# A change to a kernel

A Trainium2 kernel in raw Bass. Each change is traced through the code before it is run; then its result is given, and at the end why.

## The inputs

From the reference program:

~~~python
kernel_name = 'mk_adaln_ffn_d1_seqx_r2_c54201'
_drawn_inputs = setup_inputs
def setup_inputs(seed: int=0):
    np.random.seed(seed)
    _w = jnp.asarray
    def _rec_inputs():
        import jax
        import jax.numpy as jnp
        _rk = jax.random.key(seed)
        x = -0.000125 + 0.9999 * jax.random.normal(jax.random.fold_in(_rk, 1), (8, 512, 1024), jnp.float32)
        _lenS = 512 - jax.random.randint(jax.random.fold_in(_rk, 7), (8,), 0, max(1, 512 // 4) + 1, jnp.int32)
        _lenS2 = 512 - jax.random.randint(jax.random.fold_in(_rk, 8), (8,), 0, max(1, 512 // 4) + 1, jnp.int32)
        cond_2048 = 0.000782532 + 0.100527 * jax.random.normal(jax.random.fold_in(_rk, 11), (8, 1024), jnp.float32)
        return (x, cond_2048)
    x, cond_2048 = _rec_inputs()
    def _L0_cond_setup():
        import jax, jax.numpy as jnp
        import numpy as np
        key = jax.random.key(seed)
        k1, k2, k3 = jax.random.split(key, 3)
        B, L, D, K = (4, 2048, 1024, 4)
        x = jax.random.normal(k1, (B, L, D), dtype=jnp.float32)
        w = jax.random.normal(k2, (K, 1, D), dtype=jnp.float32) * 0.1
        b = jax.random.normal(k3, (D,), dtype=jnp.float32) * 0.1
        return {'x': x, 'w': w, 'b': b}
    _L0_cond_all = _L0_cond_setup()
    _L0_cond_in = {k: v for k, v in _L0_cond_all.items() if k in ('b',)}
    del _L0_cond_all
    def _L0_ffn_setup():
        import jax, jax.numpy as jnp
        import numpy as np
        B, S, H, E = (2, 2048, 1024, 8)
        key = jax.random.key(seed)
        k1, k2, k3 = jax.random.split(key, 3)
        x = jax.random.normal(k1, (B, S, H), dtype=jnp.float32)
        w_router = jax.random.normal(k2, (E, H), dtype=jnp.float32) * (1.0 / np.sqrt(H))
        w_experts = jax.random.normal(k3, (E, H, H), dtype=jnp.float32) * (1.0 / np.sqrt(H))
        return {'x': x, 'w_router': w_router, 'w_experts': w_experts}
    _L0_ffn_all = _L0_ffn_setup()
    _L0_ffn_in = {k: v for k, v in _L0_ffn_all.items() if k in ('w_router', 'w_experts')}
    del _L0_ffn_all
    return {'x': x, 'cond_2048': cond_2048, 'L0_cond_b': _L0_cond_in['b'], 'L0_ffn_w_router': _L0_ffn_in['w_router'], 'L0_ffn_w_experts': _L0_ffn_in['w_experts']}
def setup_inputs(seed=0):
    import zlib
    import numpy as np
    out = dict(_drawn_inputs(seed))
    spreads = {}
    factors = {}
    for name, (base, spread) in spreads.items():
        noise = np.random.default_rng([zlib.crc32(name.encode()), seed]).standard_normal(out[name].shape)
        drawn = base * np.exp(spread * noise) if base else spread * noise
        out[name] = jnp.asarray(drawn.astype(out[name].dtype))
    for name, factor in factors.items():
        out[name] = (out[name] * factor).astype(out[name].dtype)
    return out
~~~

## The kernel

This version passes the check below. Lines that stand in the diff are not repeated here, as marked.

~~~python
from contextlib import ExitStack
import numpy as np
import concourse.bass as bass
from concourse import mybir
ALU = mybir.AluOpType
# ... lines 6 to 11 stand in the diff
P = 128
BATCH, SEQ, H, TAPS, EXPERTS = 8, 512, 1024, 8, 8
# ... lines 14 to 31 stand in the diff
C_TILE = C_SLOT + SLOTS
C_ROW = C_TILE + TILES
C_SPLIT = C_ROW + 1
N_CONST = C_SPLIT + TILES
def shape_constants():
    c = np.zeros((P, N_CONST), np.float32)
    c[:, C_IDENT:C_IDENT + P] = np.eye(P)
    c[:, C_BEFORE:C_BEFORE + P] = np.triu(np.ones((P, P)), 1)
    c[:, C_ONES:C_ONES + P] = 1.0
    c[:, C_IOTA:C_IOTA + P] = np.arange(P)
    c[:, C_FIRST:C_FIRST + EXPERTS] = EXPERTS - np.arange(EXPERTS)
    c[:, C_SLOT:C_SLOT + SLOTS] = np.arange(SLOTS)
    c[:, C_TILE:C_TILE + TILES] = np.arange(TILES) + 1
    c[:, C_ROW] = np.arange(P)
# ... lines 46 to 62 stand in the diff
        def sb(name, shape, dt=F32):
            return ctx.enter_context(nc.sbuf_tensor(name, shape, dt))
# ... lines 65 to 81 stand in the diff
        chosen = sb("chosen", [P, TILES, EXPERTS])
        scan = sb("scan", [P, 2, TILES, EXPERTS])
        small = sb("small", [P, 6, EXPERTS])
        many = sb("many", [P, EXPERTS, TILES])
        pos = sb("pos", [P, TILES])
        pos_i = sb("pos_i", [P, 3, TILES], I32)
# ... lines 88 to 116 stand in the diff
        turned = sem("turned")
        turn_copied = sem("turn_copied")
        logit_done = sem("logit_done")
        y_out = [sem(f"y_out{n}") for n in range(2)]
        route_step = sem("route_step")
        chosen_ready = sem("chosen_ready")
        ranked = sem("ranked")
        hot_ready = sem("hot_ready")
# ... lines 125 to 215 stand in the diff
                for k in range(RING):
# ... lines 217 to 241 stand in the diff
                ins.then_inc(route_step, 1)
                dve.wait_ge(route_step, steps[0])
            def per_token(a):
# ... lines 245 to 251 stand in the diff
            step(nc.vector.tensor_tensor(pick[:, :, :], pick[:, :, :], per_tile(cst[:, C_FIRST:C_FIRST + EXPERTS]), ALU.mult))
            step(nc.vector.tensor_reduce(top[:, :], pick[:, :, :], AX.X, ALU.max))
            step(nc.vector.tensor_scalar(top[:, :], top[:, :], 1.0, None, ALU.max))
            nc.vector.tensor_tensor(chosen[:, :, :], per_token(top[:, :]), per_tile(cst[:, C_FIRST:C_FIRST + EXPERTS]),
# ... lines 256 to 263 stand in the diff
                step(nc.vector.tensor_tensor(scan[:, 1 - src, d:], scan[:, src, d:], scan[:, src, :TILES - d], ALU.add))
                src, d = 1 - src, 2 * d
            count = scan[:, src, TILES - 1]
# ... lines 267 to 286 stand in the diff
            step(nc.vector.tensor_reduce(pos[:, :], pick[:, :, :], AX.X, ALU.add))
            step(nc.vector.tensor_copy(pos_i[:, 0, :], pos[:, :]))
            step(nc.vector.tensor_scalar(pos_i[:, 1, :], pos_i[:, 0, :], P - 1, None, ALU.bitwise_and))
            step(nc.vector.tensor_scalar(pos_i[:, 2, :], pos_i[:, 0, :], 7, None, ALU.logical_shift_right))
            step(nc.vector.tensor_tensor(row_hot, pos_i[:, 1, :].unsqueeze(2).to_broadcast([P, TILES, P]),
                                         cst[:, C_IOTA:C_IOTA + P].unsqueeze(1).to_broadcast([P, TILES, P]), ALU.is_equal))
            step(nc.vector.tensor_tensor(slot_eq, pos_i[:, 2, :].unsqueeze(2).to_broadcast([P, TILES, SLOTS]),
                                         cst[:, C_SLOT:C_SLOT + SLOTS].unsqueeze(1).to_broadcast([P, TILES, SLOTS]),
                                         ALU.is_equal))
            nc.vector.tensor_scalar(slot_hot[:, :, 0:SLOTS], slot_eq, cst[:, C_ROW:C_ROW + 1], None, ALU.mult
                                    ).then_inc(hot_ready, 1)
# ... lines 298 to 308 stand in the diff
            step(nc.vector.scalar_tensor_tensor(out=ids[:, 3, :], in0=ids[:, 1, :], scalar=float(P), in1=ids[:, 0, :],
# ... lines 310 to 367 stand in the diff
                mm = nc.tensor.matmul(ids_ps, row_hot[:, t, :], slot_hot[:, t, :], start=(t == 0), stop=(t == TILES - 1))
# ... lines 369 to 398 stand in the diff
                gemm(0, k, True)
            with pe.Fori(1, ROUNDS - 1) as i:
                for k in range(RING):
                    turn(i + (k + 1) // RING, (k + 1) % RING, False)
                    gemm(i, k, False)
            for k in range(RING):
                if k + 1 < RING:
                    turn(ROUNDS - 1, k + 1, False)
                gemm(ROUNDS - 1, k, False)
        @block.gpsimd
# ... lines 409 to 422 stand in the diff
                at = bass.IndirectOffsetOnAxis(ap=idx[:, k:k + 1].bitcast(U32), axis=0)
                nc.gpsimd.indirect_dma_start(y_row[:, k, :], None, y_dram, at, bounds_check=last_token,
                                             oob_is_err=False).then_inc(y_got[k], 16)
                nc.gpsimd.indirect_dma_start(x_row[:, k, :], None, x_rows, at, bounds_check=last_token,
                                             oob_is_err=False).then_inc(x_got[k], 16)
            def scatter(i, k):
                pool.wait_ge(res_done, i * RING + k + 1)
                pool.sem_inc(scatter_issued, 1)
                at = bass.IndirectOffsetOnAxis(ap=idx[:, k:k + 1].bitcast(U32), axis=0)
# ... lines 432 to 444 stand in the diff
                scatter(i - 1, 1)
                gather(i, 1, False)
                scatter(i - 1, 2)
                gather(i, 2, False)
                scatter(i, 0)
            scatter(ROUNDS - 1, 1)
            scatter(ROUNDS - 1, 2)
            for k in range(RING):
                pool.wait_ge(row_out[k], 16 * ROUNDS)
def kernel(x, cond_2048, L0_cond_b, L0_ffn_w_router, L0_ffn_w_experts):
    import numpy as _np
    import concourse.bacc as _bacc
    from concourse import mybir as _mybir
# ... lines 458 to 464 stand in the diff
        "router": _np.asarray(L0_ffn_w_router).reshape(EXPERTS, HC, P).transpose(2, 1, 0),
        "experts": _np.asarray(L0_ffn_w_experts).reshape(EXPERTS, H, HC, P).transpose(0, 3, 2, 1),
        "consts": shape_constants(),
    }
    arrays = {k: _np.ascontiguousarray(v) for k, v in arrays.items()}
    nc = _bacc.Bacc("TRN2", target_bir_lowering=False, num_devices=1)
    args = [nc.dram_tensor(k, v.shape, _mybir.dt.from_np(v.dtype), kind="ExternalInput").ap() for k, v in arrays.items()]
    out = nc.dram_tensor("out", (TOKENS, H), _mybir.dt.float32, kind="ExternalOutput").ap()
    build(nc, *args, out)
    r = _run(nc, [arrays], core_ids=[0])
    return r.results[0]["out"].reshape(BATCH, SEQ, H)
~~~

## The check

Each version is built for the chip and then run in the instruction-level simulator with its race detector on. The run must end, and the outputs must be finite and agree with the reference within bounds. A version can fail by a data race, a semaphore race, a deadlock, NaN or inf, wrong values, a read of memory that it has not written, or a refusal by the build. The simulator fills memory that was never written with NaN and refuses most reads of bytes that still belong to an earlier tile.

## Change 1, to the kernel above

~~~diff
--- before.py
+++ after.py
@@ -6,6 +6,7 @@
 ACT = mybir.ActivationFunctionType
 AX = mybir.AxisListType
 F32 = mybir.dt.float32
+F32R = mybir.dt.float32r
 BF16 = mybir.dt.bfloat16
 I32 = mybir.dt.int32
 U32 = mybir.dt.uint32
@@ -14,18 +15,27 @@
 TOKENS = BATCH * SEQ
 HC = H // P
 TILES = TOKENS // P
-TPB = SEQ // P
 PAD = TAPS - 1
 HALF = 512
+GROUP = 2
+GROUPS = BATCH // GROUP
+TPG = GROUP * SEQ // P
 SLOTS = (TOKENS + EXPERTS * (P - 1)) // P
 RING = 3
 ROUNDS = SLOTS // RING
 assert ROUNDS * RING == SLOTS
+HI, LO = 0, 1
 WBUFS = 2
-PE_TAPS = [list(range(3 if c % 2 == 0 else 2)) for c in range(HC)]
-DVE_TAPS = [[k for k in range(TAPS) if k not in PE_TAPS[c]] for c in range(HC)]
-N_DIAG = max(len(t) for t in PE_TAPS)
-CONV_BANKS = 3
+RAW = 4
+W_SIZE = 2 * HC * H
+PE_COUNT = [4, 0, 0, 4, 4, 0, 2, 4]
+PE_TAPS = [list(range(n)) for n in PE_COUNT]
+ACT_TAP = TAPS - 1
+DVE_TAPS = [[k for k in range(TAPS) if k >= n and (n or k != ACT_TAP)] for n in PE_COUNT]
+PE_CHUNKS = [c for c in range(HC) if PE_COUNT[c]]
+N_PE = len(PE_CHUNKS)
+DIAG = {ck: n for n, ck in enumerate((c, k) for c in range(HC) for k in PE_TAPS[c])}
+LAG = 4
 C_IDENT, C_BEFORE, C_ONES, C_IOTA = 0, P, 2 * P, 3 * P
 C_FIRST = 4 * P
 C_SLOT = C_FIRST + EXPERTS
@@ -46,17 +56,18 @@
     c[:, C_SPLIT:C_SPLIT + TILES] = P * np.arange(TILES)
     return c
 def dve_schedule():
+    lanes = [[(c, k) for c in range(n, HC, 2) for k in DVE_TAPS[c]] for n in range(2)]
     order, last, done = [], {}, {}
-    for c in range(0, HC, 2):
-        for n in range(max(len(DVE_TAPS[c]), len(DVE_TAPS[c + 1]))):
-            for cc in (c, c + 1):
-                if n < len(DVE_TAPS[cc]):
-                    order.append((cc, DVE_TAPS[cc][n], last.get(cc)))
-                    last[cc] = len(order) - 1
-                    done[cc] = len(order)
+    for n in range(max(map(len, lanes))):
+        for lane in lanes:
+            if n < len(lane):
+                c, k = lane[n]
+                order.append((c, k, last.get(c)))
+                last[c] = len(order) - 1
+                done[c] = len(order)
     return order, done
 DVE_ORDER, DVE_DONE = dve_schedule()
-DVE_PER_BATCH = len(DVE_ORDER)
+DVE_PER_GROUP = len(DVE_ORDER)
 def build(nc, x_t, x_rows, conv_w, conv_b, router, experts, consts, out):
     ctx = ExitStack()
     with ctx:
@@ -65,17 +76,26 @@
         def sem(name):
             return ctx.enter_context(nc.semaphore(name))
         y_dram = nc.dram_tensor("y_dram", [TOKENS, H], F32, kind="Internal").ap()
+        x_size, y_size = HC * GROUP * (PAD + SEQ), HC * GROUP * SEQ
+        w_at = -(-nc.sbuf_base // 32) * 32
+        w_all = sb("w_all", [P, max(WBUFS * W_SIZE, (WBUFS - 1) * W_SIZE + x_size + y_size)], F32R)
+        assert nc.sbuf_base >= w_at + 4 * WBUFS * W_SIZE
+        conv_at = w_at + 4 * (WBUFS - 1) * W_SIZE
+        x_sb = nc.alloc_sbuf_tensor_at("x_sb", [P, HC, GROUP, PAD + SEQ], F32, offset=conv_at)
+        y_t = nc.alloc_sbuf_tensor_at("y_t", [P, HC, GROUP, SEQ], F32, offset=conv_at + 4 * x_size)
+        w_raw = sb("w_raw", [P, RAW, H])
+        rows = sb("rows", [P, 2 * RING, H])
+        y_row, x_row = rows[:, 0:RING, :], rows[:, RING:2 * RING, :]
+        stage = [rows[:, 2 * n:2 * n + 2, :].rearrange("p a n -> p (a n)").rearrange("p (j n) -> p j n", j=TPG)
+                 for n in range(2)]
+        ys_at = -(-nc.sbuf_base // 32) * 32
+        ys = sb("ys", [P, 2, RING, HC, P], F32R)
+        assert len(DIAG) * P <= 2 * RING * HC * P and nc.sbuf_base >= ys_at + 4 * 2 * RING * HC * P
+        diag = nc.alloc_sbuf_tensor_at("diag", [P, len(DIAG), P], F32, offset=ys_at)
         cst = sb("cst", [P, N_CONST])
         taps = sb("taps", [P, HC, TAPS])
         bias = sb("bias", [P, HC])
         wr = sb("wr", [P, HC, EXPERTS])
-        diag = sb("diag", [P, HC, N_DIAG, P])
-        x_sb = sb("x_sb", [P, 2, HC, PAD + SEQ])
-        y_t = sb("y_t", [P, 2, HC, SEQ])
-        y_row = sb("y_row", [P, RING, H])
-        x_row = sb("x_row", [P, RING, H])
-        ys_t = sb("ys_t", [P, RING, HC, P])
-        w_sb = sb("w_sb", [P, WBUFS, HC, H])
         logits = sb("logits", [P, TILES, EXPERTS])
         top = sb("top", [P, TILES])
         pick = sb("pick", [P, TILES, EXPERTS])
@@ -88,29 +108,31 @@
         slot_cmp = sb("slot_cmp", [P, SLOTS, EXPERTS])
         slot_f = sb("slot_f", [P, SLOTS])
         slot_expert = sb("slot_expert", [P, SLOTS], I32)
-        slot_end = sb("slot_end", [P, EXPERTS], I32)
+        slot_first = sb("slot_first", [P, SLOTS], I32)
         ids = sb("ids", [P, 4, SLOTS])
         ids_i = sb("ids_i", [P, SLOTS], I32)
         idx = sb("idx", [P, RING], I32)
+        w_sb = w_all[:, 0:WBUFS * W_SIZE]
         ident = cst[:, C_IDENT:C_IDENT + P]
-        x_flat = x_sb[:, :, :, :].rearrange("p a c s -> p (a c s)")
+        x_flat = x_sb[:, :, :, :].rearrange("p c b s -> p (c b s)")
         nA, nB = TILES * P // 2, TILES * SLOTS
         row_hot = x_flat[:, 0:nA].bitcast(BF16).rearrange("p (t r) -> p t r", t=TILES)
         slot_hot = x_flat[:, nA:nA + nB].bitcast(BF16).rearrange("p (t s) -> p t s", t=TILES)
         slot_eq = x_flat[:, nA + nB:nA + 2 * nB].rearrange("p (t s) -> p t s", t=TILES)
         ps = ctx.enter_context(nc.psum_tensor("ps", [P, 8, HALF], F32))
-        conv_ps = [ps[:, n, :] for n in range(CONV_BANKS)]
-        logit_ps = ps[:, 3, 0:TILES * EXPERTS].rearrange("p (t e) -> p t e", t=TILES)
-        rank_ps = ps[:, 4, 0:TILES * EXPERTS].rearrange("p (t e) -> p t e", t=TILES)
-        total_ps = ps[:, 5, 0:TILES * EXPERTS].rearrange("p (t e) -> p t e", t=TILES)
-        ids_ps = ps[:, 3, 0:2 * SLOTS]
+        conv_ps = [ps[:, 2 * n:2 * n + 2, :] for n in range(2)]
+        logit_ps = ps[:, 4, 0:TILES * EXPERTS].rearrange("p (t e) -> p t e", t=TILES)
+        rank_ps = ps[:, 0, 0:TILES * EXPERTS].rearrange("p (t e) -> p t e", t=TILES)
+        total_ps = ps[:, 1, 0:TILES * EXPERTS].rearrange("p (t e) -> p t e", t=TILES)
+        ids_ps = ps[:, 2, 0:2 * SLOTS]
         turn_ps = [ps[:, 6 + h, :] for h in range(2)]
+        turn_both = ps[:, 6:8, :].rearrange("p a n -> p (a n)")
         out_ps = [ps[:, 2 * k:2 * k + 2, :].rearrange("p a n -> p (a n)") for k in range(RING)]
         const_in = sem("const_in")
         diag_ready = sem("diag_ready")
         pads_zero = sem("pads_zero")
         rows_zero = sem("rows_zero")
-        x_in = [sem(f"x_in{n}") for n in range(2)]
+        x_in = [sem(f"x_in{c}") for c in range(HC)]
         conv_mm = sem("conv_mm")
         conv_seed = sem("conv_seed")
         taps_done = sem("taps_done")
@@ -125,91 +147,113 @@
         ids_done = sem("ids_done")
         slots_ready = sem("slots_ready")
         ids_ready = sem("ids_ready")
-        w_in = [sem(f"w_in{n}") for n in range(WBUFS)]
-        w_ready = sem("w_ready")
+        raw_in = [sem(f"raw_in{n}") for n in range(RAW)]
+        w_hi = sem("w_hi")
+        w_split = sem("w_split")
         idx_ready = sem("idx_ready")
         gather_issued = sem("gather_issued")
         scatter_issued = sem("scatter_issued")
         y_got = [sem(f"y_got{n}") for n in range(RING)]
         x_got = [sem(f"x_got{n}") for n in range(RING)]
         ys_turned = sem("ys_turned")
-        ys_ready = sem("ys_ready")
+        ys_hi = sem("ys_hi")
+        ys_lo = sem("ys_lo")
         gemm_done = sem("gemm_done")
         res_done = sem("res_done")
         row_out = [sem(f"row_out{n}") for n in range(RING)]
         block = ctx.enter_context(nc.Block())
-        PAIRS = BATCH // 2
+        def pe_units(g, c):
+            return g * N_PE + sum(m <= c for m in PE_CHUNKS)
         @block.sync
         def _(sp):
-            for dst, src in ((cst[:, :], consts), (taps[:, :, :], conv_w), (bias[:, :], conv_b),
-                             (wr[:, :, :], router)):
+            def load_x(g, c):
+                src = x_t[g, c] if isinstance(g, int) else x_t[bass.ds(g, 1), c].rearrange("g p b s -> (g p) b s")
+                sp.dma_start(x_sb[:, c, :, PAD:], src).then_inc(x_in[c], 16)
+            def load_raw(e, c, first):
+                if not first:
+                    sp.wait_ge(w_split, e * HC + (c + 1 - RAW))
+                src = (experts[e, :, c, :] if isinstance(e, int)
+                       else experts[bass.ds(e, 1), :, c, :].rearrange("e p f -> (e p) f"))
+                sp.dma_start(w_raw[:, c % RAW, :], src).then_inc(raw_in[c % RAW], 16)
+            def store_y(g, m):
+                sp.wait_ge(turn_copied, (g * HC + 2 * m + 2) * 2)
+                sp.dma_start(y_dram[bass.ds(g * (TPG * P), TPG * P), 2 * m * P:(2 * m + 2) * P]
+                             .rearrange("(j p) n -> p j n", p=P), stage[m % 2]).then_inc(y_out[m % 2], 16)
+            for dst, src in ((cst[:, :], consts), (taps[:, :, :], conv_w)):
                 sp.dma_start(dst, src).then_inc(const_in, 16)
-            def load_x(b, n):
-                sp.dma_start(x_sb[:, n, :, PAD:], x_t[bass.ds(b, 1)].rearrange("b p c s -> (b p) c s")
-                             if not isinstance(b, int) else x_t[b]).then_inc(x_in[n], 16)
-            def store_y(b, n):
-                for j in range(TPB):
-                    sp.wait_ge(turn_copied, (b * TPB + j + 1) * 2)
-                    sp.dma_start(y_dram[bass.ds((b * TPB + j) * P, P), :], y_row[:, j % 2, :]).then_inc(y_out[j % 2], 16)
             load_x(0, 0)
-            load_x(1, 1)
-            for e in range(WBUFS):
-                sp.dma_start(w_sb[:, e], experts[e]).then_inc(w_in[e], 16)
-            with sp.Fori(0, PAIRS - 1) as i:
-                for n in range(2):
-                    sp.wait_ge(taps_done, (i * 2 + n + 1) * DVE_PER_BATCH)
-                    load_x(i * 2 + n + 2, n)
-                    store_y(i * 2 + n, n)
-            for n in range(2):
-                store_y(BATCH - 2 + n, n)
-            for e in range(WBUFS):
-                sp.wait_ge(w_in[e], 16)
-                sp.sem_inc(w_ready, 1)
-            sp.wait_ge(slots_ready, 1)
-            with sp.Fori(1, EXPERTS // WBUFS) as i:
-                for n in range(WBUFS):
-                    end = sp.value_load(slot_end[0:1, bass.ds(i * WBUFS + n - WBUFS, 1)], min_val=0, max_val=SLOTS)
-                    sp.wait_ge(gemm_done, end)
-                    sp.dma_start(w_sb[:, n], experts[bass.ds(i * WBUFS + n, 1)].rearrange("e p c f -> (e p) c f")
-                                 ).then_inc(w_in[n], 16)
-                    sp.wait_ge(w_in[n], (i + 1) * 16)
-                    sp.sem_inc(w_ready, 1)
+            for dst, src in ((bias[:, :], conv_b), (wr[:, :, :], router)):
+                sp.dma_start(dst, src).then_inc(const_in, 16)
+            for c in range(1, HC):
+                load_x(0, c)
+            for c in range(RAW):
+                load_raw(0, c, True)
+            with sp.Fori(0, GROUPS - 1) as g:
+                for c in range(HC):
+                    sp.wait_ge(taps_done, g * DVE_PER_GROUP + DVE_DONE[c])
+                    load_x(g + 1, c)
+                    if c % 2 == 1 and c > 2:
+                        store_y(g, (c - 3) // 2)
+                store_y(g, HC // 2 - 1)
+            for m in range(HC // 2):
+                store_y(GROUPS - 1, m)
+            for c in range(RAW, HC):
+                load_raw(0, c, False)
+            with sp.Fori(1, EXPERTS) as e:
+                for c in range(HC):
+                    load_raw(e, c, False)
         @block.scalar
         def _(act):
             act.wait_ge(const_in, 64)
-            def batch(b, n, first):
+            act.wait_ge(pads_zero, 1)
+            def seed(g, c, first):
+                if not first:
+                    act.wait_ge(logit_done, (g - 1) * HC + c + 1)
+                if PE_COUNT[c]:
+                    act.wait_ge(conv_mm, pe_units(g, c))
+                    nc.scalar.activation(y_t[:, c, :, :], conv_ps[PE_CHUNKS.index(c) % 2], ACT.Identity,
+                                         bias=bias[:, c:c + 1]).then_inc(conv_seed, 1)
+                else:
+                    act.wait_ge(x_in[c], (g + 1) * 16)
+                    nc.scalar.activation(y_t[:, c, :, :], x_sb[:, c, :, ACT_TAP:ACT_TAP + SEQ], ACT.Identity,
+                                         bias=bias[:, c:c + 1], scale=taps[:, c, ACT_TAP:ACT_TAP + 1]).then_inc(conv_seed, 1)
+            def copy_out(g, c, first):
+                for h in range(2):
+                    act.wait_ge(turned, (g * HC + c) * 2 + h + 1)
+                    if c % 2 == 0 and h == 0 and not (first and c < 4):
+                        act.wait_ge(y_out[c // 2 % 2], g * 32 + c // 4 * 16)
+                    nc.scalar.copy(stage[c // 2 % 2][:, 4 * h:4 * h + 4, c % 2 * P:(c % 2 + 1) * P],
+                                   turn_ps[h].rearrange("p (j n) -> p j n", j=TPG // 2)).then_inc(turn_copied, 1)
+            for c in range(HC):
+                seed(0, c, True)
+                if c >= LAG:
+                    copy_out(0, c - LAG, True)
+            with act.Fori(1, GROUPS) as g:
                 for c in range(HC):
-                    act.wait_ge(conv_mm, b * HC + c + 1)
-                    if not first:
-                        act.wait_ge(logit_done, (b - 1) * TPB)
-                    nc.scalar.activation(y_t[:, n, c, :], conv_ps[c % CONV_BANKS] if isinstance(b, int) else
-                                         conv_bank(b, c), ACT.Identity, bias=bias[:, c:c + 1]).then_inc(conv_seed, 1)
-            def conv_bank(b, c):
-                return conv_ps[c % CONV_BANKS]
-            def rows(b, n, first):
-                for j in range(TPB):
-                    for h in range(2):
-                        act.wait_ge(turned, (b * TPB + j) * 2 + h + 1)
-                        if h == 0 and not (first and j < 2):
-                            act.wait_ge(y_out[j % 2], ((b * TPB + j) // 2) * 16 if isinstance(b, int)
-                                        else b * (TPB // 2 * 16) + (j // 2) * 16)
-                        nc.scalar.copy(y_row[:, j % 2, h * HALF:(h + 1) * HALF], turn_ps[h]).then_inc(turn_copied, 1)
-            batch(0, 0, True)
-            batch(1, 1, True)
-            rows(0, 0, True)
-            with act.Fori(1, PAIRS) as i:
-                batch(i * 2, 0, False)
-                rows(i * 2 - 1, 1, False)
-                batch(i * 2 + 1, 1, False)
-                rows(i * 2, 0, False)
-            rows(BATCH - 1, 1, False)
+                    seed(g, c, False)
+                    copy_out(g - (c < LAG), (c - LAG) % HC, False)
+            for c in range(LAG, HC):
+                copy_out(GROUPS - 1, c, False)
+            def high(e, buf, c):
+                act.wait_ge(raw_in[c % RAW], (e * (HC // RAW) + (c // RAW + 1)) * 16)
+                nc.scalar.copy(w_sb[:, bass.ds(buf * W_SIZE + c * H, H)], w_raw[:, c % RAW, :]).then_inc(w_hi, 1)
+            for c in range(HC):
+                high(0, 0, c)
+            act.wait_ge(slots_ready, 1)
+            act.wait_ge(ids_ready, 1)
             def slot(i, k, first):
-                for h in range(2):
-                    act.wait_ge(ys_turned, (i * RING + k) * 2 + h + 1)
-                    if not first:
-                        act.wait_ge(gemm_done, i * RING + (k + 1 - RING))
-                    nc.scalar.copy(ys_t[:, k, 4 * h:4 * h + 4, :].rearrange("p c s -> p (c s)"), turn_ps[h]
-                                   ).then_inc(ys_ready, 1)
+                t = i * RING + k
+                act.wait_ge(ys_turned, t + 1)
+                if not first:
+                    act.wait_ge(gemm_done, i * RING + (k + 1 - RING))
+                nc.scalar.copy(ys[:, HI, k, :, :].rearrange("p c s -> p (c s)"), turn_both).then_inc(ys_hi, 1)
+                new = act.value_load(slot_first[0:1, bass.ds(t, 1)], min_val=0, max_val=1)
+                with act.If(new == 1):
+                    e = act.value_load(slot_expert[0:1, bass.ds(t, 1)], min_val=0, max_val=EXPERTS - 2)
+                    if not (first and k == 0):
+                        act.wait_ge(gemm_done, t)
+                    for c in range(HC):
+                        high(e + 1, (e + 1) % WBUFS, c)
             for k in range(RING):
                 slot(0, k, True)
             with act.Fori(1, ROUNDS) as i:
@@ -217,25 +261,27 @@
                     slot(i, k, False)
         @block.vector
         def _(dve):
-            for n in range(2):
-                nc.vector.memset(x_sb[:, n, :, 0:PAD], 0.0).then_inc(pads_zero, 1)
-            nc.vector.memset(y_row[:, 2, :], 0.0).then_inc(rows_zero, 1)
-            nc.vector.memset(x_row[:, :, :], 0.0).then_inc(rows_zero, 1)
+            nc.vector.memset(x_sb[:, :, :, 0:PAD], 0.0).then_inc(pads_zero, 1)
+            nc.vector.memset(rows[:, 4:2 * RING, :], 0.0).then_inc(rows_zero, 1)
             dve.wait_ge(const_in, 64)
-            dve.wait_ge(pads_zero, 2)
-            def batch(b, n, half):
-                dve.wait_ge(x_in[n], (half + 1) * 16)
-                for m, (c, k, before) in enumerate(DVE_ORDER):
+            dve.wait_ge(pads_zero, 1)
+            with dve.Fori(0, GROUPS) as g:
+                for c, k, before in DVE_ORDER:
                     if before is None:
-                        dve.wait_ge(conv_seed, b * HC + c + 1)
+                        dve.wait_ge(x_in[c], (g + 1) * 16)
+                        dve.wait_ge(conv_seed, g * HC + c + 1)
                     else:
-                        dve.wait_ge(taps_done, b * DVE_PER_BATCH + before + 1)
-                    y = y_t[:, n, c, :]
-                    nc.vector.scalar_tensor_tensor(out=y, in0=x_sb[:, n, c, k:k + SEQ], scalar=taps[:, c, k:k + 1],
+                        dve.wait_ge(taps_done, g * DVE_PER_GROUP + before + 1)
+                    y = y_t[:, c, :, :]
+                    nc.vector.scalar_tensor_tensor(out=y, in0=x_sb[:, c, :, k:k + SEQ], scalar=taps[:, c, k:k + 1],
                                                    in1=y, op0=ALU.mult, op1=ALU.add).then_inc(taps_done, 1)
-            with dve.Fori(0, PAIRS) as i:
-                for n in range(2):
-                    batch(i * 2 + n, n, i)
+            def low(e, buf, c):
+                dve.wait_ge(w_hi, e * HC + c + 1)
+                nc.vector.tensor_tensor(w_sb[:, bass.ds(buf * W_SIZE + (HC + c) * H, H)], w_raw[:, c % RAW, :],
+                                        w_sb[:, bass.ds(buf * W_SIZE + c * H, H)].bitcast(F32), ALU.subtract
+                                        ).then_inc(w_split, 1)
+            for c in range(HC):
+                low(0, 0, c)
             steps = [0]
             def step(ins):
                 steps[0] += 1
@@ -245,7 +291,7 @@
                 return a.unsqueeze(2).to_broadcast([P, TILES, EXPERTS])
             def per_tile(a):
                 return a.unsqueeze(1).to_broadcast([P, TILES, EXPERTS])
-            dve.wait_ge(logit_done, TILES)
+            dve.wait_ge(logit_done, GROUPS * HC)
             step(nc.vector.tensor_copy(logits[:, :, :], logit_ps))
             step(nc.vector.tensor_reduce(top[:, :], logits[:, :, :], AX.X, ALU.max))
             step(nc.vector.tensor_tensor(pick[:, :, :], logits[:, :, :], per_token(top[:, :]), ALU.is_equal))
@@ -256,8 +302,7 @@
                                     ALU.is_equal).then_inc(chosen_ready, 1)
             dve.wait_ge(ranked, 1)
             step(nc.vector.tensor_copy(scan[:, 0], total_ps))
-            src = 0
-            d = 1
+            src, d = 0, 1
             while d < TILES:
                 nc.vector.tensor_copy(scan[:, 1 - src, 0:d], scan[:, src, 0:d]).then_inc(route_step, 1)
                 steps[0] += 1
@@ -267,20 +312,18 @@
             step(nc.vector.tensor_tensor(many[:, :, :], count.unsqueeze(2).to_broadcast([P, EXPERTS, TILES]),
                                          cst[:, C_SPLIT:C_SPLIT + TILES].unsqueeze(1).to_broadcast([P, EXPERTS, TILES]),
                                          ALU.is_gt))
-            step(nc.vector.tensor_reduce(small[:, 0, :], many[:, :, :], AX.X, ALU.add))
-            step(nc.vector.tensor_scalar(small[:, 0, :], small[:, 0, :], 1.0, None, ALU.max))
+            step(nc.vector.tensor_reduce(small[:, 2, :], many[:, :, :], AX.X, ALU.add))
+            step(nc.vector.tensor_scalar(small[:, 2, :], small[:, 2, :], 1.0, None, ALU.max))
+            step(nc.vector.tensor_copy(small[:, 0, :], small[:, 2, :]))
             ends, d = 0, 1
             while d < EXPERTS:
                 nc.vector.tensor_copy(small[:, 1 - ends, 0:d], small[:, ends, 0:d]).then_inc(route_step, 1)
                 steps[0] += 1
-                if d == 1:
-                    nc.vector.tensor_copy(small[:, 2, :], small[:, ends, :]).then_inc(route_step, 1)
-                    steps[0] += 1
                 step(nc.vector.tensor_tensor(small[:, 1 - ends, d:], small[:, ends, d:], small[:, ends, :EXPERTS - d], ALU.add))
                 ends, d = 1 - ends, 2 * d
-            end = small[:, ends, :]
-            step(nc.vector.tensor_tensor(small[:, 3, :], end, small[:, 2, :], ALU.subtract))
-            step(nc.vector.tensor_scalar(small[:, 4, :], small[:, 3, :], float(P), None, ALU.mult))
+            end, start = small[:, ends, :], small[:, 3, :]
+            step(nc.vector.tensor_tensor(start, end, small[:, 2, :], ALU.subtract))
+            step(nc.vector.tensor_scalar(small[:, 4, :], start, float(P), None, ALU.mult))
             step(nc.vector.tensor_tensor(pick[:, :, :], rank_ps, per_tile(small[:, 4, :]), ALU.add))
             step(nc.vector.tensor_tensor(pick[:, 1:, :], pick[:, 1:, :], scan[:, src, :TILES - 1], ALU.add))
             step(nc.vector.tensor_tensor(pick[:, :, :], pick[:, :, :], chosen[:, :, :], ALU.mult))
@@ -298,11 +341,17 @@
             nc.vector.tensor_tensor(slot_hot[:, :, SLOTS:], slot_eq,
                                     cst[:, C_TILE:C_TILE + TILES].unsqueeze(2).to_broadcast([P, TILES, SLOTS]),
                                     ALU.mult).then_inc(hot_ready, 1)
-            step(nc.vector.tensor_tensor(slot_cmp[:, :, :], cst[:, C_SLOT:C_SLOT + SLOTS].unsqueeze(2).to_broadcast([P, SLOTS, EXPERTS]),
-                                         end.unsqueeze(1).to_broadcast([P, SLOTS, EXPERTS]), ALU.is_ge))
+            def per_slot(a, n):
+                return a.unsqueeze(1).to_broadcast([P, SLOTS, n])
+            def slots(n):
+                return cst[:, C_SLOT:C_SLOT + SLOTS].unsqueeze(2).to_broadcast([P, SLOTS, n])
+            step(nc.vector.tensor_tensor(slot_cmp[:, :, :], slots(EXPERTS), per_slot(end, EXPERTS), ALU.is_ge))
             step(nc.vector.tensor_reduce(slot_f[:, :], slot_cmp[:, :, :], AX.X, ALU.add))
             step(nc.vector.tensor_scalar(slot_expert[:, :], slot_f[:, :], float(EXPERTS - 1), None, ALU.min))
-            nc.vector.tensor_copy(slot_end[:, :], end).then_inc(slots_ready, 1)
+            step(nc.vector.tensor_tensor(slot_cmp[:, :, 0:EXPERTS - 1], slots(EXPERTS - 1),
+                                         per_slot(start[:, 0:EXPERTS - 1], EXPERTS - 1), ALU.is_equal))
+            step(nc.vector.tensor_reduce(slot_f[:, :], slot_cmp[:, :, 0:EXPERTS - 1], AX.X, ALU.add))
+            nc.vector.tensor_copy(slot_first[:, :], slot_f[:, :]).then_inc(slots_ready, 1)
             dve.wait_ge(ids_done, 1)
             step(nc.vector.tensor_copy(ids[:, 0:2, :].rearrange("p a s -> p (a s)"), ids_ps))
             step(nc.vector.tensor_scalar(ids[:, 2, :], ids[:, 1, :], 0.5, float(2 * TOKENS), ALU.is_lt, ALU.mult))
@@ -310,58 +359,77 @@
                                                 op0=ALU.mult, op1=ALU.add))
             nc.vector.scalar_tensor_tensor(out=ids_i[:, :], in0=ids[:, 3, :], scalar=float(-P), in1=ids[:, 2, :],
                                            op0=ALU.add, op1=ALU.add).then_inc(ids_ready, 1)
-            def slot(i, k):
+            dve.wait_ge(slots_ready, 1)
+            def residual(i, k):
                 dve.wait_ge(gemm_done, i * RING + k + 1)
                 dve.wait_ge(x_got[k], (i + 1) * 16)
                 nc.vector.tensor_tensor(x_row[:, k, :], out_ps[k], x_row[:, k, :], ALU.add).then_inc(res_done, 1)
-            with dve.Fori(0, ROUNDS) as i:
+            def slot(i, k, first):
+                t = i * RING + k
+                dve.wait_ge(ys_hi, t + 1)
+                nc.vector.tensor_tensor(ys[:, LO, k, :, :].rearrange("p c s -> p (c s)"), turn_both,
+                                        ys[:, HI, k, :, :].rearrange("p c s -> p (c s)").bitcast(F32), ALU.subtract
+                                        ).then_inc(ys_lo, 1)
+                if not (first and k == 0):
+                    residual(i if k else i - 1, (k - 1) % RING)
+                new = dve.value_load(slot_first[0:1, bass.ds(t, 1)], min_val=0, max_val=1)
+                with dve.If(new == 1):
+                    e = dve.value_load(slot_expert[0:1, bass.ds(t, 1)], min_val=0, max_val=EXPERTS - 2)
+                    for c in range(HC):
+                        low(e + 1, (e + 1) % WBUFS, c)
+            for k in range(RING):
+                slot(0, k, True)
+            with dve.Fori(1, ROUNDS) as i:
                 for k in range(RING):
-                    slot(i, k)
+                    slot(i, k, False)
+            residual(ROUNDS - 1, RING - 1)
         @block.tensor
         def _(pe):
             pe.wait_ge(const_in, 64)
-            pe.wait_ge(diag_ready, sum(len(t) for t in PE_TAPS))
-            pe.wait_ge(pads_zero, 2)
-            def conv(b, n, half, first):
-                pe.wait_ge(x_in[n], (half + 1) * 16)
+            pe.wait_ge(diag_ready, len(DIAG))
+            pe.wait_ge(pads_zero, 1)
+            def conv(g, c, first):
+                n = PE_CHUNKS.index(c)
+                pe.wait_ge(x_in[c], (g + 1) * 16)
+                if not (first and n < 2):
+                    back = PE_CHUNKS[n - 2]
+                    pe.wait_ge(conv_seed, (g if n >= 2 else g - 1) * HC + back + 1)
+                for b in range(GROUP):
+                    for k in PE_TAPS[c]:
+                        mm = nc.tensor.matmul(conv_ps[n % 2][:, b, :], diag[:, DIAG[c, k], :], x_sb[:, c, b, k:k + SEQ],
+                                              start=(k == PE_TAPS[c][0]), stop=(k == PE_TAPS[c][-1]))
+                mm.then_inc(conv_mm, 1)
+            def post(g, c, first):
+                pe.wait_ge(taps_done, g * DVE_PER_GROUP + DVE_DONE[c])
+                y = y_t[:, c, :, :].rearrange("p b s -> p (b s)")
+                for h in range(2):
+                    if not (first and c == 0):
+                        pe.wait_ge(turn_copied, (g * HC + c) * 2 + h - 1)
+                    for q in range(TPG // 2):
+                        j = h * (TPG // 2) + q
+                        tr = nc.tensor.transpose(turn_ps[h][:, q * P:(q + 1) * P], y[:, j * P:(j + 1) * P], ident)
+                    tr.then_inc(turned, 1)
+                for j in range(TPG):
+                    mm = nc.tensor.matmul(ps[:, 4, bass.ds((g * TPG + j) * EXPERTS, EXPERTS)], y[:, j * P:(j + 1) * P],
+                                          wr[:, c, :], start=(c == 0 and j == 0), stop=(c == HC - 1 and j == TPG - 1),
+                                          skip_group_check=True)
+                mm.then_inc(logit_done, 1)
+            for c in range(HC):
+                if PE_COUNT[c]:
+                    conv(0, c, True)
+                if c >= LAG:
+                    post(0, c - LAG, True)
+            with pe.Fori(1, GROUPS) as g:
                 for c in range(HC):
-                    if not (first and c < CONV_BANKS):
-                        prev = c - CONV_BANKS if c >= CONV_BANKS else (c + HC - 1 - (HC - 1 - c) % CONV_BANKS) - HC
-                        back = max(m for m in range(HC) if m % CONV_BANKS == c % CONV_BANKS) - HC if c < CONV_BANKS else c - CONV_BANKS
-                        pe.wait_ge(conv_seed, b * HC + back + 1)
-                    for k in PE_TAPS[c]:
-                        mm = nc.tensor.matmul(conv_ps[c % CONV_BANKS], diag[:, c, k, :], x_sb[:, n, c, k:k + SEQ],
-                                              start=(k == PE_TAPS[c][0]), stop=(k == PE_TAPS[c][-1]))
-                    mm.then_inc(conv_mm, 1)
-            def post(b, n, first):
-                pe.wait_ge(taps_done, (b + 1) * DVE_PER_BATCH)
-                for j in range(TPB):
-                    cols = slice(j * P, (j + 1) * P)
-                    for h in range(2):
-                        if not (first and j == 0):
-                            pe.wait_ge(turn_copied, (b * TPB + j) * 2 + h - 1)
-                        for q in range(4):
-                            tr = nc.tensor.transpose(turn_ps[h][:, q * P:(q + 1) * P], y_t[:, n, 4 * h + q, cols], ident)
-                        tr.then_inc(turned, 1)
-                    for c in range(HC):
-                        mm = nc.tensor.matmul(logit_tile(b, j), y_t[:, n, c, cols], wr[:, c, :],
-                                              start=(c == 0), stop=(c == HC - 1))
-                    mm.then_inc(logit_done, 1)
-            def logit_tile(b, j):
-                return ps[:, 3, bass.ds((b * TPB + j) * EXPERTS, EXPERTS)]
-            conv(0, 0, 0, True)
-            conv(1, 1, 0, False)
-            post(0, 0, True)
-            with pe.Fori(1, PAIRS) as i:
-                conv(i * 2, 0, i, False)
-                post(i * 2 - 1, 1, False)
-                conv(i * 2 + 1, 1, i, False)
-                post(i * 2, 0, False)
-            post(BATCH - 1, 1, False)
+                    if PE_COUNT[c]:
+                        conv(g, c, False)
+                    post(g - (c < LAG), (c - LAG) % HC, False)
+            for c in range(LAG, HC):
+                post(GROUPS - 1, c, False)
             pe.wait_ge(chosen_ready, 1)
             hot = chosen[:, :, :].rearrange("p t e -> p (t e)")
-            nc.tensor.matmul(ps[:, 4, 0:TILES * EXPERTS], cst[:, C_BEFORE:C_BEFORE + P], hot, start=True, stop=True)
-            nc.tensor.matmul(ps[:, 5, 0:TILES * EXPERTS], cst[:, C_ONES:C_ONES + P], hot, start=True, stop=True
+            nc.tensor.matmul(ps[:, 0, 0:TILES * EXPERTS], cst[:, C_BEFORE:C_BEFORE + P], hot, start=True, stop=True)
+            nc.tensor.matmul(ps[:, 1, 0:TILES * EXPERTS], cst[:, C_ONES:C_ONES + P], hot, start=True, stop=True
                              ).then_inc(ranked, 1)
             pe.wait_ge(hot_ready, 2)
             for t in range(TILES):
@@ -369,30 +437,29 @@
             mm.then_inc(ids_done, 1)
             def turn(i, k, first):
                 pe.wait_ge(y_got[k], (i + 1) * 16)
-                for h in range(2):
-                    if not first:
-                        pe.wait_ge(ys_ready, (i * RING + k) * 2 + (h - 1))
-                    for q in range(4):
-                        c = 4 * h + q
-                        tr = nc.tensor.transpose(turn_ps[h][:, q * P:(q + 1) * P], y_row[:, k, c * P:(c + 1) * P], ident)
-                    tr.then_inc(ys_turned, 1)
+                if not first:
+                    pe.wait_ge(ys_lo, i * RING + k)
+                for c in range(HC):
+                    tr = nc.tensor.transpose(turn_ps[c // 4][:, c % 4 * P:(c % 4 + 1) * P],
+                                             y_row[:, k, c * P:(c + 1) * P], ident)
+                tr.then_inc(ys_turned, 1)
             def gemm(i, k, first):
-                e = pe.value_load(slot_expert[0:1, bass.ds(i * RING + k, 1)] if not isinstance(i, int)
-                                  else slot_expert[0:1, i * RING + k:i * RING + k + 1], min_val=0, max_val=EXPERTS - 1)
-                pe.wait_ge(ys_ready, (i * RING + k) * 2 + 2)
-                pe.wait_ge(w_ready, e + 1)
+                e = pe.value_load(slot_expert[0:1, bass.ds(i * RING + k, 1)], min_val=0, max_val=EXPERTS - 1)
+                pe.wait_ge(ys_lo, i * RING + k + 1)
+                pe.wait_ge(w_split, (e + 1) * HC)
                 if not first:
                     pe.wait_ge(res_done, i * RING + (k + 1 - RING))
-                buf = e % WBUFS
-                w_flat = w_sb[:, :, :, :].rearrange("p b c f -> p (b c f)")
+                at = (e % WBUFS) * W_SIZE
                 for c in range(HC):
-                    for f in range(2):
-                        mm = nc.tensor.matmul(out_ps[k][:, f * HALF:(f + 1) * HALF], ys_t[:, k, c, :],
-                                              w_flat[:, bass.ds(buf * (HC * H) + (c * H + f * HALF), HALF)],
-                                              start=(c == 0), stop=(c == HC - 1))
+                    for a, b in ((HI, HI), (HI, LO), (LO, HI)):
+                        for f in range(2):
+                            mm = nc.tensor.matmul(out_ps[k][:, f * HALF:(f + 1) * HALF], ys[:, a, k, c, :],
+                                                  w_sb[:, bass.ds(at + ((b * HC + c) * H + f * HALF), HALF)],
+                                                  start=(c == 0 and (a, b) == (HI, HI)),
+                                                  stop=(c == HC - 1 and (a, b) == (LO, HI)))
                 mm.then_inc(gemm_done, 1)
             pe.wait_ge(slots_ready, 1)
-            pe.wait_ge(rows_zero, 2)
+            pe.wait_ge(rows_zero, 1)
             turn(0, 0, True)
             for k in range(RING):
                 turn((k + 1) // RING, (k + 1) % RING, False)
@@ -409,14 +476,12 @@
         def _(pool):
             last_token = pool.alloc_register("last_token")
             pool.wait_ge(const_in, 64)
-            for c in range(HC):
-                for k in PE_TAPS[c]:
-                    nc.gpsimd.tensor_scalar(diag[:, c, k, :], ident, taps[:, c, k:k + 1], None, ALU.mult
-                                            ).then_inc(diag_ready, 1)
+            for (c, k), n in DIAG.items():
+                nc.gpsimd.tensor_scalar(diag[:, n, :], ident, taps[:, c, k:k + 1], None, ALU.mult).then_inc(diag_ready, 1)
             def gather(i, k, first):
                 if not first:
                     pool.wait_ge(row_out[k], i * 16)
-                    pool.wait_ge(ys_turned, (i * RING + k) * 2 + (2 - 2 * RING))
+                    pool.wait_ge(ys_turned, i * RING + (k + 1 - RING))
                 nc.gpsimd.tensor_copy(idx[:, k:k + 1], ids_i[:, bass.ds(i * RING + k, 1)]).then_inc(idx_ready, 1)
                 pool.wait_ge(idx_ready, i * RING + k + 1)
                 pool.sem_inc(gather_issued, 1)
@@ -432,13 +497,12 @@
                 nc.gpsimd.indirect_dma_start(out, at, x_row[:, k, :], None, bounds_check=last_token,
                                              oob_is_err=False).then_inc(row_out[k], 16)
             pool.reg_mov(last_token, TOKENS - 1)
-            pool.wait_ge(y_out[0], 16 * TILES // 2)
-            pool.wait_ge(y_out[1], 16 * TILES // 2)
-            pool.wait_ge(rows_zero, 2)
+            for n in range(2):
+                pool.wait_ge(y_out[n], 16 * GROUPS * HC // 4)
+            pool.wait_ge(rows_zero, 1)
             pool.wait_ge(ids_ready, 1)
-            gather(0, 0, True)
-            gather(0, 1, True)
-            gather(0, 2, True)
+            for k in range(RING):
+                gather(0, k, True)
             scatter(0, 0)
             with pool.Fori(1, ROUNDS) as i:
                 gather(i, 0, False)
@@ -458,7 +522,7 @@
     from concourse.bass_utils import run_bass_kernel_spmd as _run
     x = _np.asarray(x)
     arrays = {
-        "x_t": x.reshape(BATCH, SEQ, HC, P).transpose(0, 3, 2, 1),
+        "x_t": x.reshape(GROUPS, GROUP, SEQ, HC, P).transpose(0, 3, 4, 1, 2),
         "x_rows": x.reshape(TOKENS, H),
         "conv_w": _np.asarray(cond_2048).reshape(TAPS, HC, P).transpose(2, 1, 0),
         "conv_b": _np.asarray(L0_cond_b).reshape(HC, P).transpose(1, 0),
~~~

### Trace

1. Hunks in order.
- Constants: GROUP=2, GROUPS=4, TPG=8, PE_COUNT, PE_CHUNKS, DIAG, LAG.
- `dve_schedule`: two lanes, even and odd chunks.
- SBUF: `w_all` (F32R) with `x_sb` and `y_t` laid over its second buffer; `rows` holds `y_row`, `x_row` and two `stage` views; `ys` overlaid by `diag`.
- PSUM: `conv_ps` is banks 0-1 and 2-3, logits bank 4, rank 0, total 1, ids 2, turns 6-7.
- Semaphores: `x_in` per chunk, `raw_in`, `w_hi`, `w_split`, `ys_hi`, `ys_lo`.
- SP: chunk loads, raw weight loads, `store_y` by column pairs.
- ACT: `seed`, `copy_out`, `high`, `slot` with If.
- DVE: group loop, `low`, routing changes, `slot_first`, `residual`.
- PE: `conv`/`post` per chunk, three-product `gemm`. Pool: diag and wait counts. Host: `x_t` layout.

2. Space. TILES=32, SLOTS=5112//128=39, ROUNDS=13. `x_size`=8·2·519=8304, `y_size`=8192, W_SIZE=16384. `w_all` is 16384+16496=32880 words, 131520 bytes. Add `w_raw` 16384, `rows` 24576, `ys` 24576: 197056. `cst` 624·4=2496, taps 256, bias 32, wr 256: 200096. logits 1024, top 128, pick 1024, chosen 1024, scan 2048, small 192, many 1024, pos 128, pos_i 384: 207072. slot_cmp 1248, three of 156, ids 624, ids_i 156, idx 12: 209580, plus under 200 of padding. The Trainium skill's SBUF page gives about 208 KiB usable, 212992. It fits. The overlay ends at 65536+65984=131520, inside `w_all`; 18 diag matrices take 2304 of 6144 words.

3. DVE schedule. Lane 0 has 4+7+4+6=21 taps, lane 1 has 7+4+7+4=22, so 43 per group. Each chunk's taps chain through `taps_done`. Chunks 1, 2 and 5 have no PE taps; ACT takes tap 7 and DVE taps 0-6, so all eight are counted once.

4. Is an x chunk reloaded early? `sp.wait_ge(taps_done, g * DVE_PER_GROUP + DVE_DONE[c])` precedes `load_x(g + 1, c)`. The last DVE tap of c follows `conv_seed`, which follows the conv matmul or the ACT read. Every reader is covered. The pads are disjoint columns.

5. Is y seeded before PE finished with it? `act.wait_ge(logit_done, (g - 1) * HC + c + 1)`: for g=1, c=0 the value is 1, raised by post(0,0) after its transposes on the same queue. Closed.

6. Conv PSUM reuse. PE_CHUNKS=[0,3,4,6,7] with n=0..4, and the target is `conv_ps[n % 2]`. Group 0: c=0 uses pair 0, c=3 pair 1, c=4 pair 0, c=6 pair 1, c=7 pair 0. The first trips skip the wait for n<2; c=4 waits for `conv_seed` 1, c=6 for 4, c=7 for 5, each the previous user of its pair.
Group 1, c=0: n=0, pair 0. `back = PE_CHUNKS[n - 2]` is PE_CHUNKS[-2]=6, so the wait is `conv_seed` ≥ 0·8+6+1=7. The last user of pair 0 is chunk 7, whose reader is seed(0,7), increment 8. The wait names the user of the other pair, because five chunks is odd. Does anything else supply the missing order?

7. Look for another path from seed(0,7) to conv(1,0). PE queue: conv(0,7), post(0,3), conv(1,0).
- post(0,3) waits for `turn_copied` 5 and 6. Copies 5 and 6 belong to copy_out(0,2). ACT order is seed(0,6), copy_out(0,2), seed(0,7), copy_out(0,3), so reaching 6 says nothing of seed(0,7).
- post(0,3) also waits for DVE_DONE[3]. Chunk 3 ends at position 11 of lane 1, while lane 0 is in chunk 2; no tap of chunk 7 is needed.
- conv(1,0) waits for `x_in[0]` 32. SP issues that load after DVE_DONE[0], with four chunk-0 taps done, and no earlier SP wait involves seed(0,7).
No path exists. The matmul with `start=True` into banks 0-1 is unordered against ACT's read of `conv_ps[0]` in seed(0,7). It is a write after read on the same bytes, and the PSUM page says a TensorE write with a ScalarE read in one bank and quadrant collides. Even where the timing usually lets ACT finish during post(0,3), nothing enforces it.

8. A middle trip, g=2: `conv_seed` ≥ 15, while seed(1,7) is increment 16; post(1,3) waits for `turn_copied` 22, the copies of chunk 2. The same hole. Chunk 3 of each later group waits for chunk 7's seed, stronger than its own pair needs, but it comes after conv(g,0). The hole repeats three times.

9. Stage and stores. Copy at c=4 waits for `y_out[0]` ≥ 32g+16, the store of m=0; at c=0, 32g, all earlier stores of that stage. Pool's total 16·4·8//4=128 equals four groups of 32. SP's store of m=3 needs copy_out(g,7), which ACT reaches after seed(g+1,3); that x chunk is already issued. No cycle.

10. Logits. `start=(c == 0 and j == 0)` clears the bank's bits once per group; earlier groups' data is finished and stays, and later columns find clear bits and overwrite. DVE's 32 = GROUPS·HC. Sound.

11. Weights. `load_raw` for c waits until the split four chunks back is done; `low` follows `w_hi`. Expert 1's `high`, and the `low` that follows it, overwrite the x and y bytes after `ids_ready`, hence after `ids_done`, the last read of `row_hot`. For later experts `act.wait_ge(gemm_done, t)` frees the buffer of expert e-1. Each expert has at least one slot through the max with 1, so `slot_first` fires seven times.

12. Slots. `turn` waits for `ys_lo` t, so banks 6-7 are free after both high and low parts; `high` and `low` of ys follow `gemm_done` t-2, the previous use of that k. `w_sb` and `ys` are both F32R in the matmul, written by ACT and DVE under that dtype; the subtraction for `ys` reads one PSUM input and one SBUF input. `rows` 0-3 are written by the stages, 4-5 by the memset, before the gathers. `residual` for t-1 comes after the low part of t and needs only gemm t-1, so it does not block.

13. Weighing. Space, the overlays, the stores and the weight pipeline hold. The remaining fault is conv(g,0) overwriting pair 0 while seed(g-1,7) may still read it, with a wait of 8(g-1)+7 where the reader is 8(g-1)+8. It is missing on every schedule, so a detector of unordered accesses should report it at group 1; wrong values would need the write to come before the read has finished. The forecast is a data race in PSUM.

Verdict before the run: it fails with a data race (chance of passing: 5 in 100).

### Result

The version failed with a data race.

~~~text
PsumBankConflict: PSUM bank conflict (core 0): PE WRITE(ps) and the earlier Activation READ(ps) both use PSUM bank 0, partitions 0-31, and nothing orders them: the earlier instruction is Activation instruction #14 and engine PE is only synchronized with Activation instructions through #13.
Prior Instruction I-308 : ACT Activation wait:S[conv_mm]>=5 out=[dt.float32@y_t_50_set+7168:[[8192, 128], [1, 1024]]] in=[dt.float32@ps_set:[[4096, 128], [1, 1024]], dt.float32@bias_set+7:[[8, 128], [1, 1]], 1, 0] func=ActivationFunctionType.Identity  update:S[conv_seed]++1
Current Instruction I-2632 :  PE Matmult wait:S[conv_seed]>=R[PE_tmp_2629] out=[dt.float32@ps_set:[[4096, 128], [1, 512]]] in=[dt.float32@x_sb_49_set:[[8304, 128], [1, 512]], dt.float32@diag_51_set:[[2304, 128], [1, 128]]] start_tensor_calc=True stop_tensor_calc=False tile_size=(128, 128) tile_position=(0, 0) 
~~~

## Trying a fix

Steps 6 to 8 found it: bank 0 in the message is in `conv_ps[0]`, Activation I-308 with `conv_mm`>=5 is seed(0,7), and PE I-2632 is conv(1,0), synchronized one Activation instruction short. `back` must name the pair's own last chunk: 7 for n=0, 6 for n=1.

~~~diff
--- before.py
+++ after.py
@@ -393,5 +393,5 @@
                 pe.wait_ge(x_in[c], (g + 1) * 16)
                 if not (first and n < 2):
-                    back = PE_CHUNKS[n - 2]
+                    back = PE_CHUNKS[n - 2] if n >= 2 else PE_CHUNKS[n::2][-1]
                     pe.wait_ge(conv_seed, (g if n >= 2 else g - 1) * HC + back + 1)
                 for b in range(GROUP):
~~~

`PE_CHUNKS[n::2][-1]` gives 7 and 6, so conv(g,0) waits for `conv_seed` 8g and chunk 3 for 8g-1, the last readers of pairs 0 and 1. seed(g-1,7) needs only conv(g-1,7) and copies whose turns precede conv(g,0) on the PE queue, so no cycle forms. No count or space changes. The remaining risk is a fault hidden after group 1, in the routing or the weight splitting, which the first run never reached. Chance of passing: 83 in 100.

The patched version passed the check.

The pass confirms that the new index closes the race, and that no fault the check detects was hidden behind it; the patched version was not run on a chip. The patch cures the fault, giving up only a start of conv(g,0) before chunk 7's seed has read, and loosening chunk 3's wait. Numbering the units through the groups in both `conv` and `seed` would mend it too. "needs only" is false: from g=2, seed(g-1,7) also waits for `logit_done` 8(g-1), raised by post(g-2,7), and copies wait for `y_out`. Both come earlier, so no cycle follows.

## Why change 1 failed

The rule is in the Trainium skill's PSUM page: PE and ACT must be kept apart per bank and quadrant, so a matmul that reuses a bank has to be ordered after the bank's own last reader. Before the change, `back` was the highest chunk with the same `m % CONV_BANKS`, less `HC`, which named that reader. On a chip an overlap raises `PSUM_COLLISION` and corrupts the read, and nothing in the failing code excludes it. How often it would happen was not run.

The trace in hindsight. Steps 6 and 7 decided it: step 6 found the wait of 7 against increment 8, and step 7 looked for another path and found none. Its claim that `turn_copied` 6 "says nothing of seed(0,7)" agrees with the message. Step 8's recount for g=2 (15 against 16, `turn_copied` 22) holds. Step 12 is wrong in one clause: `residual` for t-1 does not need only gemm t-1, since it also waits for `x_got[k]`. Pool issues that gather right after the `y_row` gather that the turn of t-1 waited for, so its conclusion that `residual` does not block stands.

The pass of the patched version settles, for the simulator, the doubts about space, the overlays, the stores and the weight pipeline, since the patch leaves them unchanged.

To carry over. When buffers rotate over a list whose length is not a multiple of the buffer count and the rotation restarts each loop trip, work out the last user of each buffer in the previous trip. Python's negative index `n - 2` can then name another buffer's user.
